# Linear-attention layer followed by a top-2 mixture-of-experts feed-forward layer

A Trainium2 kernel in raw Bass, and a series of changes to it. Each change is traced through the code, then its result is given.

Each engine runs its own instruction list: on TensorE, ScalarE and VectorE a written-out head for the first sequences, then `step` for t from 2 (from 3 on ScalarE) to `NB + 1`, in which `do` places up to three sequences at different stages. TensorE forms transposes, keys, queries, attention outputs, router logits and expert places in eight PSUM banks that are reused under several names; ScalarE and VectorE evacuate them, and the Sync and Pool queues move data. Tokens are then processed in `CHUNKS` expert chunks, with fp32 operands split into high and low parts. Semaphores order the engines, many of them counted per sequence and half (`s.n * CH + c + 1`), while short dependent runs on VectorE use chain semaphores. Several SBUF tensors are opened and closed at once so that later tensors take the same bytes.

## The inputs

The reference program's inputs, by name, type and shape:

~~~text
L0_attn_x: float32 [8, 1024, 128]
L0_attn_w_qkv: float32 [384, 128]
L0_attn_w_out: float32 [128, 128]
L0_ffn_W_router: float32 [8, 128]
L0_ffn_b_router: float32 [8]
L0_ffn_experts_inter: float32 [8, 128, 512]
L0_ffn_experts_out: float32 [8, 512, 128]
~~~

## The kernel

This version passes the check below. Parts that the changes do not touch are left out, as marked.

~~~python
from contextlib import ExitStack
import concourse.bass as bass
from concourse import mybir
F32 = mybir.dt.float32
F32R = mybir.dt.float32r
BF16 = mybir.dt.bfloat16
I32 = mybir.dt.int32
U32 = mybir.dt.uint32
ALU = mybir.AluOpType
ACT = mybir.ActivationFunctionType
AX = mybir.AxisListType
P = 128
HEADS = 16
TOP = 2
LN_EPS = 1e-5
NORM_MIN = 1e-6
ON_QUEUE = 16
HEAD_WARM = (14, 8)
FAR = 16384.0
class Seq:
    def __init__(self, n, parity, half):
        self.n, self.u, self.half = n, parity, half
    @staticmethod
    def fixed(n):
        return Seq(n, n % 2, n // 2)
# ... lines 26 to 38 left out
    def __init__(self, eng, sem, per, first=0):
        self.eng, self.sem, self.per, self.first = eng, sem, per, first
    def begin(self, b):
        self.base, self.j = (b.n - self.first) * self.per, 0
# ... lines 43 to 47 left out
    def after(self, j):
        self.eng.wait_ge(self.sem, self.base + j)
    def link(self, ins):
        self.after(self.tick(ins))
    def end(self):
        assert self.j == self.per, (self.j, self.per)
def moe_layer(nc, x, w_qkv, w_out, w_router, b_router, w_inter, w_exp_out, out):
    NB, S, D = x.shape
    E, _, I = w_inter.shape
    TILES = S // P
    CH = 2
    TC = TILES // CH
    HD = D // HEADS
    CAP = -(-NB * S * 5 // (E * 4))
    ET = CAP // P
    PAIR = 2
    NCH = ET // PAIR
    IB = I // P
    PAY = D + 2 * E
    ROWS = NB * S * TOP
    ON = D + HEADS
    AHEAD = 2
    CHUNKS = E * NCH
    KEPT = 16
    EARLY = 4
    assert D == P and CAP % P == 0 and ET % PAIR == 0 and TC * P == 512
    x_v = x.rearrange("b (p t) d -> b p t d", p=P)
    out_v = out.rearrange("b (p t) d -> b p t d", p=P)
    shares = nc.dram_tensor("shares", [ROWS, D], F32).ap()
    shares_v = shares.rearrange("(b p t) d -> b p (t d)", b=NB, p=P)
    places = nc.dram_tensor("places", [E * CAP, PAY], F32).ap()
    blank_v = places.rearrange("(e p t) c -> e p (t c)", e=E, p=P)
    places_v = places.rearrange("(e m p t) c -> e m p (t c)", e=E, m=NCH, p=P)
    w2_v = w_exp_out.rearrange("e (c p) h -> e p c h", p=P)
    with ExitStack() as ctx:
        def sb(name, shape, dt=F32):
            return ctx.enter_context(nc.sbuf_tensor(name, shape, dt))
        def sem(name):
            return ctx.enter_context(nc.semaphore(name))
        bank = [ctx.enter_context(nc.psum_tensor(f"bank{i}", [P, 512], F32)) for i in range(8)]
        ident = sb("ident", [P, P])
        ident_bf = sb("ident_bf", [P, P], BF16)
        before = sb("before", [P, P], BF16)
        ones_bf = sb("ones_bf", [P, P], BF16)
# ... lines 92 to 96 left out
        w_t = sb("w_t", [P, 4, P])
        wr_t = sb("wr_t", [P, E])
        minus_one = sb("minus_one", [P, 1])
        pair_id = sb("pair_id", [P, NB, TILES])
# ... lines 101 to 104 left out
        gt_sb = sb("gt_sb", [P, D])
        kvn = sb("kvn", [P, ON])
        nrm = sb("nrm", [P, CH, TC * HEADS])
        rnrm = sb("rnrm", [P, CH, TC * HEADS])
        logit = sb("logit", [P, TILES, E])
        top_val = sb("top_val", [P, TILES, 8])
        top_idx = sb("top_idx", [P, TILES, 8], U32)
# ... lines 112 to 130 left out
        with nc.sbuf_tensor("pair_late", [P, NB - EARLY, TILES, TOP, D], F32) as pair_late:
# ... lines 132 to 134 left out
        with nc.sbuf_tensor("x1t", [P, CH, 512], F32) as x1t:
            pass
        rt_hl = [sb(f"rt_{h}", [P, 2, PAIR * P], F32R) for h in ("hi", "lo")]
        with nc.sbuf_tensor("w_raw", [P, 4, P], F32) as w_raw:
            pass
        with nc.sbuf_tensor("short", [P, NCH, E, NB - 1], F32) as short, \
                nc.sbuf_tensor("late", [P, NCH, E], F32) as late, \
                nc.sbuf_tensor("not_full", [P, NB - 1, E], F32) as not_full, \
                nc.sbuf_tensor("last_chunk", [P, NB - 1, E], F32) as last_chunk, \
                nc.sbuf_tensor("last_of", [P, NB - 1], F32) as last_of:
            pass
        yt = sb("yt", [P, 2, PAIR * P])
        with nc.sbuf_tensor("w1", [P, E, I], F32) as w1:
            pass
        hid_hl = [sb(f"hid_{h}", [P, 2, IB, PAIR * P], F32R) for h in ("hi", "lo")]
        with nc.sbuf_tensor("empty", [P, ET, PAY], F32) as empty, \
                nc.sbuf_tensor("zeros", [P, TILES * TOP * D], F32) as zeros, \
                nc.sbuf_tensor("wr_raw", [E, P], F32) as wr_raw, \
                nc.sbuf_tensor("wr_raw_t", [P, E], F32) as wr_raw_t, \
                nc.sbuf_tensor("ones_f", [P, P], F32) as ones_f, \
                nc.sbuf_tensor("centre", [P, P], F32) as centre:
            pass
        yo = sb("yo", [P, KEPT, PAIR, D])
        with nc.sbuf_tensor("pair_early", [P, EARLY, TILES, TOP, D], F32) as pair_early:
# ... lines 159 to 213 left out
        pair_summed, out_ready, out_stored = sem("pair_summed"), sem("out_ready"), sem("out_stored")
        b_t0, b_t1, b_k, b_q, b_g, b_o0, b_o1, b_y = bank
        o_bank = [b_o0, b_o1]
        def k_bank(s, c):
            return b_o0 if c == 1 and isinstance(s.n, int) and s.n == 0 else b_k
        b_t = [b_t0, b_t1]
        GT0, KV0 = 160, 320
        POS0 = TILES * E
        def run(eng, step, first, last, loop):
            def doer(b, t, last_t):
                def do(work, k, *part, first=0):
                    if t - k >= first and last_t - k < NB:
                        work(b.shift(-k), *part)
# ... lines 227 to 248 left out
        def pair(b):
            return pair_early[:, b] if b < EARLY else pair_late[:, b - EARLY]
        def w1_bank(e):
            return b_q if e % 2 else b_k
        block = ctx.enter_context(nc.Block())
        @block.sync
        def _(sp):
            def load_x(b):
                wait(sp, x_in[b.u], b.half * ON_QUEUE)
                sp.dma_start(xs[:, b.n, :, 0:D], x_v[b.n]).then_inc(x_in[b.u], ON_QUEUE)
# ... lines 259 to 261 left out
            sp.dma_start(wr_raw[:], w_router).then_inc(w_in, ON_QUEUE)
            sp.dma_start(bias_e[:], b_router.rearrange("(a e) -> a e", a=1).to_broadcast([P, E])).then_inc(wr_in, ON_QUEUE)
            load_x(Seq.fixed(1))
            with sp.Fori(1, NB // 2) as i:
# ... lines 266 to 270 left out
            def load_w2(e):
                wait(sp, w2_lo_ready, e - 1)
                sp.dma_start(w2[:, e % 2], w2_v[e]).then_inc(w2_in[e % 2], ON_QUEUE)
# ... lines 274 to 302 left out
        def _(pool):
# ... lines 304 to 324 left out
            g.iota(number_e[:], pattern=[[0, TILES], [1, E]], base=0, channel_multiplier=0,
                   allow_small_or_imprecise_dtypes=True).then_inc(const_done, 1)
            g.iota(base_e[:], pattern=[[0, TILES], [CAP, E]], base=int(FAR), channel_multiplier=0,
                   allow_small_or_imprecise_dtypes=True).then_inc(const_done, 1)
            g.iota(pair_id[:], pattern=[[TOP * S, NB], [TOP, TILES]], base=0, channel_multiplier=TOP * TILES,
                   allow_small_or_imprecise_dtypes=True).then_inc(payload_ids, 1)
            g.iota(limit[:], pattern=[[PAIR * P, NCH]], base=PAIR * P, channel_multiplier=0,
                   allow_small_or_imprecise_dtypes=True).then_inc(limits_set, 1)
            def arrived(b):
                pool.wait_ge(sent[b], TILES * TOP * ON_QUEUE)
                pool.sem_inc(landed, 1)
# ... lines 336 to 389 left out
            def settled(c):
                pool.wait_ge(shared[c % KEPT], (c // KEPT + 1) * (PAIR * ON_QUEUE))
                pool.sem_inc(stored, 1)
# ... lines 393 to 406 left out
        def _(pe):
            mm, turn = nc.tensor.matmul, nc.tensor.transpose
            pe.wait_ge(const_done, 8)
            pe.wait_ge(w_in, 3 * ON_QUEUE)
            for c in range(4):
                turn(b_t0[:, c * P:(c + 1) * P], w_raw[:, c, :], ident[:])
            turn(b_t1[:, 0:E], wr_raw[:], ident[0:E, 0:E]).then_inc(w_turned, 1)
            def plus_one(b_out):
                mm(b_out[:].rearrange("p (k n) -> p k n", n=P), ones_bf[0:1, :],
                   ones_bf[0:1, :].rearrange("p (a n) -> p a n", a=1).to_broadcast([1, TC, P]), start=True, stop=False)
            def turn_x(s, c):
                pe.wait_ge(xn_ready, s.n * CH + (c + 1))
                wait(pe, x1t_ready[c], s.n - 1)
                for k in range(TC):
                    ins = turn(b_t[c][:, k * P:(k + 1) * P], xn[:, s.u, c * TC + k, 0:D], ident[:])
                ins.then_inc(x_turned[c], 1)
            def make_k(s, c):
# ... lines 424 to 427 left out
                plus_one(b)
                for k in range(TC):
                    ins = mm(b[:, k * P:(k + 1) * P], xt[:, c, k * P:(k + 1) * P], w_t[:, 1, :],
                             start=False, stop=(k == TC - 1))
                ins.then_inc(k_made, 1)
            def make_q(s, c):
                pe.wait_ge(xt_ready[c], s.n + 1)
                wait(pe, phiq_ready, s.n * CH + c)
                plus_one(b_q)
                mm(b_q[:], w_t[:, 0, :], xt[:, c, :], start=False, stop=True).then_inc(q_made, 1)
            def make_g(s, c):
                pe.wait_ge(phik_ready, s.n * CH + (c + 1))
                if c == 0:
                    wait(pe, kvn_ready, s.n)
                for k in range(TC):
                    ins = mm(b_g[:, 0:D + 1], phik[:, c, k * P:(k + 1) * P], xn[:, s.u, c * TC + k, :],
                             start=(c == 0 and k == 0), stop=(c == 1 and k == TC - 1))
                ins.then_inc(g_made if c else g_half, 1)
            def turn_g(s):
                pe.wait_ge(g_kept, s.n + 1)
                turn(b_g[:, GT0:GT0 + P], g_sb[:, 0:D], ident[:]).then_inc(g_turned, 1)
            def make_kv(s):
                pe.wait_ge(gt_kept, s.n + 1)
                mm(b_g[:, KV0:KV0 + P], gt_sb[:], w_t[:, 2, :], start=True, stop=True).then_inc(kv_made, 1)
            def make_o(s, c):
                if c == 0:
                    pe.wait_ge(kvn_ready, s.n + 1)
                pe.wait_ge(phiq_ready, s.n * CH + (c + 1))
                wait(pe, o_ready, s.n * CH + c)
                for k in range(TC):
                    ins = mm(o_bank[k // 2][:, (k % 2) * 256:(k % 2) * 256 + ON],
                             phiqt[:, s.u, c, k * P:(k + 1) * P], kvn[:], start=True, stop=True)
                ins.then_inc(o_made, 1)
            def turn_o(s, c):
                pe.wait_ge(o_ready, s.n * CH + (c + 1))
                wait(pe, xt_ready[c], s.n + 2, NB)
                wait(pe, x1t_ready[c], s.n)
                for k in range(TC):
                    ins = turn(b_t[c][:, k * P:(k + 1) * P], on[:, c, k * P:(k + 1) * P], ident[:])
                ins.then_inc(o_turned[c], 1)
            def make_y(s, c):
# ... lines 469 to 471 left out
                else:
                    pe.wait_ge(x1_ready, s.n * CH + 1)
                for k in range(TC):
                    ins = mm(b_y[:, k * P:(k + 1) * P], ot[:, c, k * P:(k + 1) * P], w_t[:, 3, :],
                             start=True, stop=True)
                ins.then_inc(y_made, 1)
            def turn_x1(s, c):
                pe.wait_ge(x1_ready, s.n * CH + (c + 1))
                wait(pe, ot_ready[c], s.n + 1)
                for k in range(TC):
                    ins = turn(b_t[c][:, k * P:(k + 1) * P], xs[:, s.n, c * TC + k, 0:D], ident[:])
                ins.then_inc(x1_turned[c], 1)
            def route(s, c):
                pe.wait_ge(x1t_ready[c], s.n + 1)
                if c == 0:
                    pe.wait_ge(x1_ready, s.n * CH + CH)
                    pe.wait_ge(wr_centred, 1)
                for k in range(TC):
                    j = c * TC + k
                    ins = mm(b_y[:, j * E:(j + 1) * E], x1t[:, c, k * P:(k + 1) * P], wr_t[:],
                             start=True, stop=True)
                if c == 1:
                    ins.then_inc(logits_made, 1)
            def positions(s):
                pe.wait_ge(mask_ready, s.n + 1)
                pos = b_y[:, POS0:2 * POS0].rearrange("p (t e) -> p t e", e=E)
                mm(pos, ones_bf[:], seen[:, s.n:s.n + 1, :].to_broadcast([P, TILES, E]),
                   start=True, stop=False)
                for j in range(TILES):
                    m = mask_bf[:, j:j + 1, :]
                    if j < TILES - 1:
                        mm(pos[:, j + 1:, :], ident_bf[:], m.to_broadcast([P, TILES - 1 - j, E]),
                           start=False, stop=False)
                    ins = mm(pos, before[:], m.to_broadcast([P, TILES, E]), start=False, stop=(j == TILES - 1))
                ins.then_inc(pos_made, 1)
            def centre_w1(e):
                if e == 0:
                    pe.wait_ge(w1_in, E * ON_QUEUE)
                    pe.wait_ge(centre_set, 1)
                    pe.wait_ge(phik_ready, NB * CH)
                elif e == 1:
                    pe.wait_ge(phiq_ready, NB * CH)
                wait(pe, w1_lo_ready, e - 1)
                mm(w1_bank(e)[:], centre[:], w1[:, e, :], start=True, stop=True).then_inc(w1_centred, 1)
            def count():
                pe.wait_ge(spots_ready, NB - 1)
                mm(b_g[:, 0:(NB - 1) * E], ones_bf[:], seen[:, 1:NB, :].rearrange("p b e -> p (b e)"),
                   start=True, stop=True).then_inc(counts_made, 1)
            def head():
                a, b = Seq.fixed(0), Seq.fixed(1)
                turn_x(a, 0)
                turn_x(a, 1)
                make_k(a, 0)
                make_k(a, 1)
                make_q(a, 0)
                make_g(a, 0)
                make_q(a, 1)
                make_g(a, 1)
                turn_x(b, 0)
                turn_g(a)
                turn_x(b, 1)
                make_kv(a)
                make_o(a, 0)
                make_k(b, 0)
                make_o(a, 1)
                turn_o(a, 0)
                make_y(a, 0)
                make_k(b, 1)
                turn_o(a, 1)
                make_y(a, 1)
                turn_x1(a, 0)
                make_q(b, 0)
                turn_x1(a, 1)
                route(a, 0)
                route(a, 1)
                make_g(b, 0)
                make_q(b, 1)
                make_g(b, 1)
                positions(a)
            def step(do, t):
                if t == NB + 1:
                    count()
                do(turn_g, 1)
                do(turn_x1, 2, 1, first=1)
                do(route, 2, 0, first=1)
                if t == NB + 1:
                    centre_w1(7)
                do(make_kv, 1)
                do(route, 2, 1, first=1)
                do(make_o, 1, 0)
                if t == NB:
                    centre_w1(0)
                do(turn_x, 0, 0)
                do(make_k, 0, 0)
                do(make_o, 1, 1)
                if t == NB:
                    centre_w1(1)
                do(turn_x, 0, 1)
                do(turn_o, 1, 0)
                do(positions, 2, first=1)
                if t == NB:
                    centre_w1(2)
                    centre_w1(3)
                do(make_q, 0, 0)
                do(make_k, 0, 1)
                do(make_y, 1, 0)
                do(turn_o, 1, 1)
                if t == NB:
                    centre_w1(4)
                do(make_g, 0, 0)
                do(make_y, 1, 1)
                if t == NB:
                    centre_w1(5)
                do(make_q, 0, 1)
                do(make_g, 0, 1)
                do(turn_x1, 1, 0)
                if t == NB:
                    centre_w1(6)
            for k in range(HEAD_WARM[0]):
                turn(b_o1[:, 0:P], ident[:], ident[:])
            pe.wait_ge(w_kept, 1)
            mm(b_y[:, 0:E], ones_f[:], wr_raw_t[:], start=True, stop=True).then_inc(wr_summed, 1)
            for k in range(HEAD_WARM[1]):
                turn(b_o1[:, 0:P], ident[:], ident[:])
            head()
            run(pe, step, 2, NB + 1, (NB + 2, NB + 2))
            def products(out, weights, moving):
                terms = [(w[a], x[b]) for w, x in zip(weights, moving) for a, b in ((0, 0), (0, 1), (1, 0))]
                for j, (w, x) in enumerate(terms):
                    ins = mm(out, w, x, start=(j == 0), stop=(j == len(terms) - 1))
                return ins
            def turn_rows(c):
                e, v = c % E, c % 2
                pe.wait_ge(rows_in[e], (c // E + 1) * ON_QUEUE)
                wait(pe, rt_lo_ready, c - 1)
                for k in range(PAIR):
                    ins = turn(bank[v][:, k * P:(k + 1) * P], rows[:, e, k, 0:D], ident[:])
                ins.then_inc(r_turned, 1)
            def hidden(c):
                e, v = c % E, c % 2
                if c == 0:
                    pe.wait_ge(w1_lo_ready, E)
                if c == 1:
                    pe.wait_ge(needs_set, 1)
                pe.wait_ge(rt_lo_ready, c + 1)
                for i in range(IB):
                    ins = products(bank[2 + 2 * v + i // 2][:, (i % 2) * 256:(i % 2) * 256 + PAIR * P],
                                   [[w[:, e, i * P:(i + 1) * P] for w in w1_hl]], [[r[:, v, :] for r in rt_hl]])
                    if i % 2:
                        ins.then_inc(h_made, 1)
            def expert_out(c):
                e, v = c % E, c % 2
                if c == 0:
                    pe.wait_ge(w2_lo_ready, E)
                if c == 1:
                    pe.wait_ge(places_read, NB)
                pe.wait_ge(h_lo_ready, c * 2 + 2)
                wait(pe, yo_ready, c - 1)
                products(bank[6 + v][:, 0:PAIR * P],
# ... lines 631 to 640 left out
        def _(act):
            f = nc.scalar.activation
            def first_norm(s, c):
# ... lines 644 to 646 left out
                elif isinstance(s.n, int) and s.n == 0:
                    act.wait_ge(half_normed, 1)
                    act.sem_inc(xn_ready, 1)
                    return
                for j in range(c * TC, (c + 1) * TC):
                    ins = f(xn[:, s.u, j, 0:D], xs[:, s.n, j, 0:D], ACT.Identity,
                            bias=ln[:, s.u, 9, TILES + j:TILES + j + 1], scale=ln[:, s.u, 8, TILES + j:TILES + j + 1])
                ins.then_inc(xn_ready, 1)
            def keep_xt(s, c):
                act.wait_ge(x_turned[c], s.n + 1)
                wait(act, q_made, (s.n - 1) * CH + (c + 1))
                nc.scalar.copy(xt[:, c, :], b_t[c][:]).then_inc(xt_ready[c], 1)
            def exp_k(s, c):
                act.wait_ge(k_made, s.n * CH + (c + 1))
                wait(act, phik_ready, (s.n - 1) * CH + (c + 1))
                f(kx[:, c, :], k_bank(s, c)[:], ACT.Exp, bias=minus_one[:]).then_inc(k_exp, 1)
            def exp_q(s, c):
                act.wait_ge(q_made, s.n * CH + (c + 1))
                wait(act, phiq_ready, (s.n - 1) * CH + (c + 1))
                f(qx[:, c, :], b_q[:], ACT.Exp, bias=minus_one[:]).then_inc(q_exp, 1)
            def keep_g(s):
                act.wait_ge(g_made, s.n + 1)
                wait(act, kvn_ready, s.n)
                nc.scalar.copy(g_sb[:], b_g[:, 0:D + 1]).then_inc(g_kept, 1)
            def keep_gt(s):
                act.wait_ge(g_turned, s.n + 1)
                nc.scalar.copy(gt_sb[:], b_g[:, GT0:GT0 + P]).then_inc(gt_kept, 1)
# ... lines 674 to 682 left out
            def keep_x1t(s, c):
                act.wait_ge(x1_turned[c], s.n + 1)
                wait(act, logits_made, s.n)
                nc.scalar.copy(x1t[:, c, :], b_t[c][:]).then_inc(x1t_ready[c], 1)
            def exp_logits(s):
                wait(act, mask_ready, s.n)
                act.wait_ge(shifted, s.n + 1)
                f(expo[:], expo[:], ACT.Exp).then_inc(exps, 1)
            def w1_hi(e):
                act.wait_ge(w1_centred, e + 1)
                nc.scalar.copy(w1_hl[0][:, e], w1_bank(e)[:]).then_inc(w1_hi_ready, 1)
# ... lines 694 to 697 left out
            def head():
                a, b, c = (Seq.fixed(n) for n in range(3))
                rough_root(a.shift(-AHEAD))
                first_norm(a, 0)
                keep_xt(a, 0)
                first_norm(a, 1)
                keep_xt(a, 1)
                rough_root(a.shift(1 - AHEAD))
                exp_k(a, 0)
                exp_k(a, 1)
                first_norm(b, 0)
                exp_q(a, 0)
                exp_q(a, 1)
                keep_xt(b, 0)
                first_norm(b, 1)
                keep_g(a)
                keep_gt(a)
                keep_xt(b, 1)
                exp_k(b, 0)
                keep_ot(a, 0)
                exp_k(b, 1)
                keep_ot(a, 1)
                keep_x1t(a, 0)
                exp_q(b, 0)
                keep_x1t(a, 1)
                rough_root(a)
                exp_q(b, 1)
                exp_logits(a)
                keep_g(b)
                keep_gt(b)
                first_norm(c, 0)
                keep_xt(c, 0)
                first_norm(c, 1)
                w2_hi(0)
            def step(do, t):
                do(exp_k, 1, 0)
                do(keep_xt, 1, 1)
                do(keep_ot, 2, 0)
                if t == NB + 1:
                    w1_hi(2)
                    w1_hi(3)
                do(exp_q, 1, 0)
                do(keep_ot, 2, 1)
                do(exp_k, 1, 1)
                if t == NB + 1:
                    w1_hi(4)
                    w1_hi(5)
                    w2_hi(7)
                do(exp_q, 1, 1)
                do(keep_g, 1)
                do(keep_x1t, 2, 0)
                do(rough_root, 2, first=-AHEAD)
                if t == NB + 1:
                    w1_hi(6)
                do(keep_gt, 1)
                do(keep_x1t, 2, 1)
                if t == NB + 1:
                    w1_hi(7)
                do(first_norm, 0, 0)
                do(exp_logits, 2)
                if t == NB:
                    w1_hi(0)
                    w1_hi(1)
                do(keep_xt, 0, 0)
                do(first_norm, 0, 1)
                if t <= NB:
                    w2_hi(t - 2)
# ... lines 765 to 773 left out
            def relu(c):
                v = c % 2
                for h in range(2):
                    act.wait_ge(h_made, c * 2 + h + 1)
                    if h == 0:
                        wait(act, e_made, c - 1)
                    f(hid_hl[0][:, v, 2 * h:2 * h + 2, :].rearrange("p i n -> p (i n)"), bank[2 + 2 * v + h][:],
                      ACT.Relu).then_inc(h_hi_ready, 1)
# ... lines 782 to 788 left out
        def _(dve):
# ... lines 790 to 801 left out
            o_links, choose_links, weigh_links, place_links = (
                Chain(dve, c, n) for c, n in ((o_chain, 4 * CH), (choose_chain, 4), (weigh_chain, 4), (place_chain, 4)))
            def first_stats(*numbers):
                for s in map(Seq.fixed, numbers):
                    dve.wait_ge(x_in[s.u], (s.half + 1) * ON_QUEUE)
                    for k in range(TILES):
                        ins = v.bn_stats(stats[:, s.n, TILES + k, :], xs[:, s.n, k, 0:D])
                    ins.then_inc(stats1_ready, 1)
# ... lines 810 to 836 left out
            def phi_k(s, c):
                dve.wait_ge(k_exp, s.n * CH + (c + 1))
                wait(dve, g_made if c else g_half, s.n)
                v.scalar_tensor_tensor(out=phik[:, c, :], in0=k_bank(s, c)[:], scalar=1.0, in1=kx[:, c, :],
                                       op0=ALU.max, op1=ALU.min).then_inc(phik_ready, 1)
            def phi_q(s, c):
                dve.wait_ge(q_exp, s.n * CH + (c + 1))
                wait(dve, o_made, (s.n - 1) * CH)
                v.scalar_tensor_tensor(out=phiqt[:, s.u, c, :], in0=b_q[:], scalar=1.0, in1=qx[:, c, :],
                                       op0=ALU.max, op1=ALU.min).then_inc(phiq_ready, 1)
            def mask_kv(s):
                dve.wait_ge(kv_made, s.n + 1)
                wait(dve, o_made, s.n * CH)
                v.tensor_tensor(kvn[:, 0:D], b_g[:, KV0:KV0 + P], head_mask[:].rearrange("p h j -> p (h j)"),
                                ALU.mult)
                v.tensor_scalar(kvn[:, D:ON], head_sel[:], g_sb[:, D:D + 1], None, ALU.mult).then_inc(kvn_ready, 1)
            def normalise_o(s, c):
                dve.wait_ge(o_made, s.n * CH + (c + 1))
                wait(dve, o_turned[c], s.n)
                ch = o_links
                if c == 0:
                    ch.begin(s)
                else:
                    ch.base, ch.j = s.n * ch.per, ch.per // 2
                def heads(h):
                    return slice(h * 2 * HEADS, (h + 1) * 2 * HEADS)
                floored = [ch.tick(v.tensor_scalar(
                    nrm[:, c, heads(h)].rearrange("p (k n) -> p k n", k=2),
                    o_bank[h][:].rearrange("p (k n) -> p k n", n=256)[:, :, D:ON], NORM_MIN, None, ALU.max))
                    for h in range(2)]
                inverse = []
                for h in range(2):
                    ch.after(floored[h])
                    inverse.append(ch.tick(v.reciprocal(rnrm[:, c, heads(h)], nrm[:, c, heads(h)])))
                for h in range(2):
                    ch.after(inverse[h])
                    src = o_bank[h][:].rearrange("p (k n) -> p k n", n=256)[:, :, 0:D]
                    r = rnrm[:, c, heads(h)].rearrange("p (k h a) -> p k h a", k=2, a=1)
                    ins = v.tensor_tensor(
                        on[:, c, h * 256:(h + 1) * 256].rearrange("p (k h j) -> p k h j", k=2, j=HD),
                        src.rearrange("p k (h j) -> p k h j", j=HD), r.to_broadcast([P, 2, HEADS, HD]), ALU.mult)
                ins.then_inc(o_ready, 1)
            def residual(s, c):
                dve.wait_ge(y_made, s.n * CH + (c + 1))
                half = xs[:, s.n, c * TC:(c + 1) * TC, 0:D]
                v.tensor_tensor(half, b_y[:].rearrange("p (t d) -> p t d", d=D), half, ALU.add).then_inc(x1_ready, 1)
                dve.wait_ge(x1_ready, s.n * CH + (c + 1))
                for k in range(TC):
                    ins = v.bn_stats(stats[:, s.n + AHEAD, c * TC + k, :], half[:, k, :])
                if c == CH - 1:
                    ins.then_inc(stats2_ready, 1)
            def bcast_e(m):
                return m[:].rearrange("p (a e) -> p a e", a=1).to_broadcast([P, TILES, E])
            def wide(m):
                return m.rearrange("p (t a) -> p t a", a=1).to_broadcast([P, TILES, E])
            def choose(s):
                dve.wait_ge(logits_made, s.n + 1)
                dve.wait_ge(ln_ready, s.n + (AHEAD + 1))
                ch = choose_links
                ch.begin(s)
                v.tensor_tensor(logit[:], b_y[:, 0:TILES * E].rearrange("p (t e) -> p t e", e=E),
                                wide(ln[:, s.u, 8, 0:TILES]), ALU.mult).then_inc(logits_kept, 1)
                dve.wait_ge(logits_kept, s.n + 1)
                ch.link(v.tensor_tensor(logit[:], logit[:], bcast_e(bias_e), ALU.add))
                for k in range(TILES):
                    ins = v.max(top_val[:, k, :], logit[:, k, :])
                ch.link(ins)
                v.tensor_tensor(expo[:], logit[:], top_val[:, :, 0:1].to_broadcast([P, TILES, E]),
                                ALU.subtract).then_inc(shifted, 1)
                for k in range(TILES):
                    ins = v.max_index(top_idx[:, k, :], top_val[:, k, :], logit[:, k, :])
                ch.link(ins)
                ch.link(v.tensor_tensor(
                    chosen[:], number_e[:].rearrange("p (a t) e -> p a t e", a=1).to_broadcast([P, TOP, TILES, E]),
                    top_idx[:, :, 0:TOP].rearrange("p t (k a) -> p k t a", a=1).to_broadcast([P, TOP, TILES, E]),
                    ALU.is_equal))
                ch.end()
                v.tensor_tensor(either[:], chosen[:, 0], chosen[:, 1], ALU.add)
            def weigh(s):
                dve.wait_ge(exps, s.n + 1)
                weight, number = xs[:, s.n, :, D:D + E], xs[:, s.n, :, D + E:PAY].bitcast(I32)
                ch = weigh_links
                ch.begin(s)
                summed = ch.tick(v.tensor_reduce(total[:, 0, :], expo[:], AX.X, ALU.add))
                v.tensor_tensor(number, chosen[:, 1], wide(pair_id[:, s.n, :]), ALU.add)
                ch.after(summed)
                ch.link(v.reciprocal(total[:, 1, :], total[:, 0, :]))
                ch.link(v.tensor_tensor(total[:, 2, :], total[:, 1, :], ln[:, s.u, 8, 0:TILES], ALU.mult))
                v.tensor_tensor(weight, expo[:], wide(total[:, 2, :]), ALU.mult)
                wait(dve, pos_made, s.n)
                v.scalar_tensor_tensor(out=mask_bf[:], in0=expo[:], scalar=0.0, in1=either[:],
                                       op0=ALU.is_gt, op1=ALU.mult).then_inc(mask_ready, 1)
                dve.wait_ge(mask_ready, s.n + 1)
                ch.link(v.scalar_tensor_tensor(out=base_m[:], in0=mask_bf[:], scalar=-FAR, in1=base_e[:],
                                               op0=ALU.mult, op1=ALU.add))
                ch.end()
            def find_places(s):
                dve.wait_ge(pos_made, s.n + 1)
                ch = place_links
                ch.begin(s)
                pos = b_y[:, POS0:2 * POS0].rearrange("p (t e) -> p t e", e=E)
                ch.tick(v.tensor_scalar(over[:], pos, float(CAP), FAR, ALU.is_ge, ALU.mult))
                v.tensor_tensor(place[:], pos, base_m[:], ALU.add).then_inc(places_read, 1)
                dve.wait_ge(places_read, s.n + 1)
                moved = ch.tick(v.tensor_tensor(place[:], place[:], over[:], ALU.add))
                v.tensor_reduce(taken[:], mask_bf[:].rearrange("p t e -> p e t"), AX.X, ALU.add)
                ch.after(moved)
                ch.link(v.tensor_tensor(
                    place_k[:].rearrange("p k t e -> p k (t e)"), chosen[:].rearrange("p k t e -> p k (t e)"),
                    place[:].rearrange("p (a t) e -> p a (t e)", a=1).to_broadcast([P, TOP, TILES * E]), ALU.mult))
                v.tensor_tensor(seen[:, s.n + 1], seen[:, s.n], taken[:], ALU.add)
                ch.link(v.tensor_reduce(choice[:], place_k[:], AX.X, ALU.add))
                ch.end()
                v.tensor_copy(spot[:, s.n], choice[:]).then_inc(spots_ready, 1)
            def keep_weights():
                dve.wait_ge(w_turned, 1)
                v.tensor_copy(w_t[:].rearrange("p c d -> p (c d)"), b_t0[:])
                v.tensor_copy(wr_raw_t[:], b_t1[:, 0:E])
                dve.wait_ge(const_done, 8)
                v.tensor_copy(ident_bf[:], ident[:]).then_inc(w_kept, 1)
                v.tensor_scalar(centre[:], ident[:], -1.0 / D, None, ALU.add).then_inc(centre_set, 1)
            def half_norm():
                dve.wait_ge(ln_ready, 1)
                for j in range(TC, TILES):
                    ins = v.tensor_scalar(xn[:, 0, j, 0:D], xs[:, 0, j, 0:D], ln[:, 0, 8, TILES + j:TILES + j + 1],
                                          ln[:, 0, 9, TILES + j:TILES + j + 1], ALU.mult, ALU.add)
                ins.then_inc(half_normed, 1)
            def centre_router():
                dve.wait_ge(wr_in, ON_QUEUE)
                dve.wait_ge(payload_ids, 1)
                dve.wait_ge(wr_summed, 1)
                v.scalar_tensor_tensor(out=wr_t[:], in0=b_y[:, 0:E], scalar=-1.0 / D, in1=wr_raw_t[:],
                                       op0=ALU.mult, op1=ALU.add).then_inc(wr_centred, 1)
            def head():
                a, b = Seq.fixed(0), Seq.fixed(1)
                first_stats(0)
                spread(a.shift(-AHEAD))
                keep_weights()
                newton(a.shift(-AHEAD))
                half_norm()
                first_stats(1)
                spread(a.shift(1 - AHEAD))
                newton(a.shift(1 - AHEAD))
                centre_router()
                phi_k(a, 0)
                phi_k(a, 1)
                first_stats(2)
                phi_q(a, 0)
                phi_q(a, 1)
                mask_kv(a)
                normalise_o(a, 0)
                phi_k(b, 0)
                normalise_o(a, 1)
                residual(a, 0)
                phi_k(b, 1)
                residual(a, 1)
                spread(a)
                phi_q(b, 0)
                newton(a)
                choose(a)
                phi_q(b, 1)
                weigh(a)
                find_places(a)
                first_stats(3)
            def low(out, x, hi):
                return v.tensor_tensor(out, x, hi.bitcast(F32), ALU.subtract)
            def w1_lo(e):
                dve.wait_ge(w1_hi_ready, e + 1)
                low(w1_hl[1][:, e], w1_bank(e)[:], w1_hl[0][:, e]).then_inc(w1_lo_ready, 1)
            def w2_lo(e):
                dve.wait_ge(w2_hi_ready, e + 1)
                low(w2_hl[1][:, e], w2[:, e % 2], w2_hl[0][:, e]).then_inc(w2_lo_ready, 1)
            def find_needs():
                dve.wait_ge(limits_set, 1)
                dve.wait_ge(counts_made, 1)
                v.tensor_tensor(
                    short[:], b_g[:, 0:(NB - 1) * E].rearrange("p (a b e) -> p a e b", a=1, e=E).to_broadcast([P, NCH, E, NB - 1]),
                    limit[:].rearrange("p (m a b) -> p m a b", a=1, b=1).to_broadcast([P, NCH, E, NB - 1]),
                    ALU.is_lt).then_inc(needs_chain, 1)
                dve.wait_ge(needs_chain, 1)
                v.tensor_reduce(late[:], short[:], AX.X, ALU.add).then_inc(needs_chain, 1)
                dve.wait_ge(needs_chain, 2)
                v.tensor_scalar(needs[:], late[:], 1.0, None, ALU.add).then_inc(needs_set, 1)
            def find_ends():
                v.tensor_reduce(last_chunk[:], short[:].rearrange("p m e b -> p b e m"), AX.X, ALU.add).then_inc(ends_chain, 1)
                v.memset(not_full[:, 0], 1.0)
                v.tensor_copy(not_full[:, 1:NB - 1], short[:, NCH - 1, :, 0:NB - 2].rearrange("p e b -> p b e"))
                dve.wait_ge(ends_chain, 1)
                v.tensor_scalar(last_chunk[:], last_chunk[:], 1.0, -float(E), ALU.max, ALU.mult).then_inc(ends_chain, 1)
                dve.wait_ge(ends_chain, 2)
                v.scalar_tensor_tensor(out=last_chunk[:], in0=last_chunk[:], scalar=float(CHUNKS + 1),
                                       in1=number_e[:, 0:NB - 1], op0=ALU.add, op1=ALU.add).then_inc(ends_chain, 1)
                dve.wait_ge(ends_chain, 3)
                v.tensor_tensor(last_chunk[:], last_chunk[:], not_full[:], ALU.mult).then_inc(ends_chain, 1)
                dve.wait_ge(ends_chain, 4)
                v.tensor_reduce(last_of[:], last_chunk[:], AX.X, ALU.max).then_inc(ends_chain, 1)
                dve.wait_ge(ends_chain, 5)
                v.tensor_scalar(ends[:], last_of[:], 1.0, None, ALU.max).then_inc(ends_set, 1)
            def step(do, t):
                if t == NB + 1:
                    find_needs()
                    w1_lo(6)
                do(mask_kv, 1)
                do(choose, 2, first=1)
                if t == NB + 1:
                    w1_lo(7)
                do(normalise_o, 1, 0)
                do(weigh, 2, first=1)
                do(phi_k, 0, 0)
                if t == NB:
                    w1_lo(0)
                if t == NB + 1:
                    w2_lo(7)
                    find_ends()
                do(find_places, 2, first=1)
                do(normalise_o, 1, 1)
                if t == NB:
                    w1_lo(1)
                do(residual, 1, 0)
                if t == NB:
                    w1_lo(2)
                    w1_lo(3)
                do(phi_q, 0, 0)
                do(phi_k, 0, 1)
                do(residual, 1, 1)
                do(spread, 1, first=-AHEAD)
                if t == NB:
                    w1_lo(4)
                do(phi_q, 0, 1)
                do(newton, 1, first=-AHEAD)
                if t in (2, 3):
                    first_stats(2 * t, 2 * t + 1)
                if t <= NB:
                    w2_lo(t - 2)
                if t == NB:
                    w1_lo(5)
            dve.wait_ge(ones_set, 1)
            head()
            run(dve, step, 2, NB + 1, (NB + 2, NB + 2))
            def split_rows(c):
                w = c % 2
                dve.wait_ge(rt_hi_ready, c + 1)
                low(rt_hl[1][:, w, :], bank[w][:, 0:PAIR * P], rt_hl[0][:, w, :]).then_inc(rt_lo_ready, 1)
            def relu(c):
                w = c % 2
                for h in range(2):
                    dve.wait_ge(h_hi_ready, c * 2 + h + 1)
                    hi, lo = (x[:, w, 2 * h:2 * h + 2, :].rearrange("p i n -> p (i n)") for x in hid_hl)
                    v.scalar_tensor_tensor(out=lo, in0=bank[2 + 2 * w + h][:], scalar=0.0, in1=hi.bitcast(F32),
                                           op0=ALU.max, op1=ALU.subtract).then_inc(h_lo_ready, 1)
            def weigh_out(c):
                e, w, r = c % E, c % 2, c % KEPT
                if c == 0:
                    dve.wait_ge(empty_stored, E * ON_QUEUE)
                    dve.wait_ge(zeros_stored, NB * ON_QUEUE)
                wait(dve, shared[r], c // KEPT * (PAIR * ON_QUEUE))
                dve.wait_ge(y_turned, c + 1)
                v.tensor_copy(row_tokens[:, r], rows[:, e, :, D + E + e:D + E + e + 1].rearrange("p t a -> p (t a)").bitcast(I32))
                for k in range(PAIR):
                    ins = v.tensor_scalar(yo[:, r, k, :], bank[6 + w][:, 256 + k * P:256 + (k + 1) * P],
                                          rows[:, e, k, D + e:D + e + 1], None, ALU.mult)
                ins.then_inc(yo_ready, 1)
            walk(split_rows, relu, lambda c: None, weigh_out)
# ... lines 1100 to 1105 left out
_INS = ["L0_attn_x", "L0_attn_w_qkv", "L0_attn_w_out", "L0_ffn_W_router", "L0_ffn_b_router",
        "L0_ffn_experts_inter", "L0_ffn_experts_out"]
_OUTS = [((8, 1024, 128), "float32")]
def kernel(**inputs):
# ... lines 1110 to 1115 left out
    for name in _INS:
        a = _np.ascontiguousarray(inputs[name])
        arrays[f"in_{name}_dram"] = a
        args.append(nc.dram_tensor(f"in_{name}_dram", a.shape, _mybir.dt.from_np(a.dtype), kind="ExternalInput").ap())
    for i, (shape, dtype) in enumerate(_OUTS):
        dt = _mybir.dt.from_np(_np.dtype(dtype))
        args.append(nc.dram_tensor(f"out_{i}_dram", shape, dt, kind="ExternalOutput").ap())
# ... lines 1123 to 1127 left out
~~~

## The check

Each version is built for the chip and then run in the instruction-level simulator with its race detector on. The run must end, and the outputs must be finite and agree with the reference within bounds. A version can fail by a data race (a PSUM bank conflict among them), a semaphore race, a deadlock, NaN or inf, wrong values, a read of memory that it has not written, or a refusal by the build. The simulator fills memory that was never written with NaN and refuses most reads of bytes that still belong to an earlier tile.

## Change 1, to the kernel above

~~~diff
--- before.py
+++ after.py
@@ -70,6 +70,8 @@
     CHUNKS = E * NCH
     KEPT = 16
     EARLY = 4
+    WIDE = 4
+    COLD = (2, 3, 4)
     assert D == P and CAP % P == 0 and ET % PAIR == 0 and TC * P == 512
     x_v = x.rearrange("b (p t) d -> b p t d", p=P)
     out_v = out.rearrange("b (p t) d -> b p t d", p=P)
@@ -488,7 +490,9 @@
                     pe.wait_ge(wr_centred, 1)
                 for k in range(TC):
                     j = c * TC + k
-                    ins = mm(b_y[:, j * E:(j + 1) * E], x1t[:, c, k * P:(k + 1) * P], wr_t[:],
+                    ins = mm(b_y[:, j * WIDE * E:(j + 1) * WIDE * E].rearrange("p (a e) -> p a e", e=E),
+                             x1t[:, c, k * P:(k + 1) * P],
+                             wr_t[:].rearrange("p (a e) -> p a e", a=1).to_broadcast([P, WIDE, E]),
                              start=True, stop=True)
                 if c == 1:
                     ins.then_inc(logits_made, 1)
@@ -517,6 +521,10 @@
                 pe.wait_ge(spots_ready, NB - 1)
                 mm(b_g[:, 0:(NB - 1) * E], ones_bf[:], seen[:, 1:NB, :].rearrange("p b e -> p (b e)"),
                    start=True, stop=True).then_inc(counts_made, 1)
+            def keep_clock(n, free):
+                for k in range(n):
+                    mm(free[:].rearrange("p (a n) -> p a n", n=P), ident_bf[:],
+                       ident_bf[:].rearrange("p (a n) -> p a n", a=1).to_broadcast([P, TC, P]), start=True, stop=True)
             def head():
                 a, b = Seq.fixed(0), Seq.fixed(1)
                 turn_x(a, 0)
@@ -528,6 +536,7 @@
                 make_q(a, 1)
                 make_g(a, 1)
                 turn_x(b, 0)
+                keep_clock(6, b_o1)
                 turn_g(a)
                 turn_x(b, 1)
                 make_kv(a)
@@ -547,6 +556,7 @@
                 make_g(b, 0)
                 make_q(b, 1)
                 make_g(b, 1)
+                keep_clock(4, b_o1)
                 positions(a)
             def step(do, t):
                 if t == NB + 1:
@@ -558,6 +568,8 @@
                     centre_w1(7)
                 do(make_kv, 1)
                 do(route, 2, 1, first=1)
+                if t in COLD:
+                    keep_clock(6, b_o1)
                 do(make_o, 1, 0)
                 if t == NB:
                     centre_w1(0)
@@ -568,9 +580,12 @@
                     centre_w1(1)
                 do(turn_x, 0, 1)
                 do(turn_o, 1, 0)
+                if t == NB + 1:
+                    keep_clock(10, b_o1)
                 do(positions, 2, first=1)
                 if t == NB:
                     centre_w1(2)
+                    keep_clock(5, b_t1)
                     centre_w1(3)
                 do(make_q, 0, 0)
                 do(make_k, 0, 1)
@@ -610,6 +625,7 @@
             def hidden(c):
                 e, v = c % E, c % 2
                 if c == 0:
+                    keep_clock(8, b_o1)
                     pe.wait_ge(w1_lo_ready, E)
                 if c == 1:
                     pe.wait_ge(needs_set, 1)
@@ -894,7 +910,7 @@
                 dve.wait_ge(ln_ready, s.n + (AHEAD + 1))
                 ch = choose_links
                 ch.begin(s)
-                v.tensor_tensor(logit[:], b_y[:, 0:TILES * E].rearrange("p (t e) -> p t e", e=E),
+                v.tensor_tensor(logit[:], b_y[:, 0:TILES * WIDE * E].rearrange("p (t e) -> p t e", e=WIDE * E)[:, :, 0:E],
                                 wide(ln[:, s.u, 8, 0:TILES]), ALU.mult).then_inc(logits_kept, 1)
                 dve.wait_ge(logits_kept, s.n + 1)
                 ch.link(v.tensor_tensor(logit[:], logit[:], bcast_e(bias_e), ALU.add))
~~~

The change makes `route` write each logit block `WIDE` times, makes `choose` read the first copy, and adds `keep_clock` matmuls into `b_o1` and `b_t1`. Two things are to be checked: whether every `keep_clock` write falls after the last pending read of its bank, and whether the widened logits and the `positions` columns of `b_y` are each read before the other overwrites them.

`normalise_o` reads `b_o1`, and its last instruction, which reads `o_bank[1]`, raises `o_ready`. The first `keep_clock` precedes `make_o(a, 0)`, when `b_o1` holds only warm-up transposes. The call before `positions(a)` stands behind `turn_o(a, 1)`, which waits for `o_ready` at 2. In steps 2 to 4, `turn_o(t - 2, 1)` has waited for 2(t - 2) + 2; from `t == NB + 1` on, `turn_o(7, 1)` has waited for 16. The `b_t1` call follows `route(6, 1)`, which waits for `x1t_ready[1]` at 7, raised by the copy in `keep_x1t` that empties `b_t1`. `turn_o(7, 1)` refills it afterwards.

`route` now fills columns 32j to 32j+32 of `b_y`, and `choose` takes 32t to 32t+8, the first copy. `positions` writes columns 64:128, over tiles 2 and 3. It waits for `mask_ready`, which `weigh` raises after `choose` has waited for `logits_kept`. Conversely, `route(s, 0)` waits for `x1_ready` at 2s+2 from `residual(s, 1)`, which VectorE issues after `find_places(s - 1)` and its `places_read` wait.

Verdict: it passes the check.

Result: the version passed the check.

## Change 2, on top of change 1

~~~diff
--- before.py
+++ after.py
@@ -490,9 +490,7 @@
                     pe.wait_ge(wr_centred, 1)
                 for k in range(TC):
                     j = c * TC + k
-                    ins = mm(b_y[:, j * WIDE * E:(j + 1) * WIDE * E].rearrange("p (a e) -> p a e", e=E),
-                             x1t[:, c, k * P:(k + 1) * P],
-                             wr_t[:].rearrange("p (a e) -> p a e", a=1).to_broadcast([P, WIDE, E]),
+                    ins = mm(b_y[:, j * E:(j + 1) * E], x1t[:, c, k * P:(k + 1) * P], wr_t[:],
                              start=True, stop=True)
                 if c == 1:
                     ins.then_inc(logits_made, 1)
@@ -575,6 +573,8 @@
                     centre_w1(0)
                 do(turn_x, 0, 0)
                 do(make_k, 0, 0)
+                if t == NB:
+                    keep_clock(5, b_t1)
                 do(make_o, 1, 1)
                 if t == NB:
                     centre_w1(1)
~~~

The change returns the matmul in `route` to one block of `E` columns per tile and adds `keep_clock(5, b_t1)` before `do(make_o, 1, 1)` at `t == NB`. Two things are to be checked: whether `b_t1` holds nothing still to be read when the added matmuls write it, and whether the columns of `b_y` that `choose` reads are those that `route` writes.

At `t == NB`, `turn_x1(6, 1)` fills `b_t1`, and `keep_x1t(6, 1)` copies it out and raises `x1t_ready[1]` to 7. `route(6, 1)` waits for that 7 and precedes `make_o(7, 0)`, `centre_w1(0)` and the added call on the TensorE queue. `turn_x(8, 1)` is not issued, because `do` demands `last_t - k < NB`. So `b_t1` holds nothing pending, and `turn_o(7, 1)` refills it later.

`route` now puts tile j at columns 8j to 8j+8 of `b_y`, 0:64 in all. `choose` still reads `b_y[:, 0:TILES * WIDE * E]` in blocks of `WIDE * E` = 32 and keeps the first 8. Tile 0 reads 0:8, which is right. Tile 1 reads 32:40, the logits of tile 4. Tiles 2 to 7 read from 64:72 up to 224:232, which `route` does not write; there the last writer is `make_y(s, 1)`, so they hold attention outputs of tiles 4 and 5.

All of this is ordered by `logits_made` and finite. Seven of eight tiles therefore pick experts and weights from foreign numbers, and the output is wrong.

Verdict: it gives wrong values.

Result: the version gave wrong values.

~~~text
output 0 (8, 1024, 128): relative error 6.562e-02 (under 2e-2 is asked for); farthest at (0, 1, 123): 0.11117441207170486 for -0.6234514713287354
~~~

## Change 3, on top of change 1

This one passes the check and is taken as given; later changes start from it.

~~~diff
--- before.py
+++ after.py
@@ -71,7 +71,7 @@
     KEPT = 16
     EARLY = 4
     WIDE = 4
-    COLD = (2, 3, 4)
+    COLD = (2,)
     assert D == P and CAP % P == 0 and ET % PAIR == 0 and TC * P == 512
     x_v = x.rearrange("b (p t) d -> b p t d", p=P)
     out_v = out.rearrange("b (p t) d -> b p t d", p=P)
@@ -580,8 +580,6 @@
                     centre_w1(1)
                 do(turn_x, 0, 1)
                 do(turn_o, 1, 0)
-                if t == NB + 1:
-                    keep_clock(10, b_o1)
                 do(positions, 2, first=1)
                 if t == NB:
                     centre_w1(2)
@@ -999,8 +997,11 @@
                 first_stats(2)
                 phi_q(a, 0)
                 phi_q(a, 1)
+                first_stats(3)
                 mask_kv(a)
+                first_stats(4)
                 normalise_o(a, 0)
+                first_stats(5)
                 phi_k(b, 0)
                 normalise_o(a, 1)
                 residual(a, 0)
@@ -1013,7 +1014,6 @@
                 phi_q(b, 1)
                 weigh(a)
                 find_places(a)
-                first_stats(3)
             def low(out, x, hi):
                 return v.tensor_tensor(out, x, hi.bitcast(F32), ALU.subtract)
             def w1_lo(e):
@@ -1051,21 +1051,23 @@
             def step(do, t):
                 if t == NB + 1:
                     find_needs()
+                    w2_lo(7)
                     w1_lo(6)
                 do(mask_kv, 1)
                 do(choose, 2, first=1)
                 if t == NB + 1:
                     w1_lo(7)
                 do(normalise_o, 1, 0)
+                if t == 2:
+                    first_stats(6)
                 do(weigh, 2, first=1)
                 do(phi_k, 0, 0)
                 if t == NB:
                     w1_lo(0)
-                if t == NB + 1:
-                    w2_lo(7)
-                    find_ends()
                 do(find_places, 2, first=1)
                 do(normalise_o, 1, 1)
+                if t == 2:
+                    first_stats(7)
                 if t == NB:
                     w1_lo(1)
                 do(residual, 1, 0)
@@ -1080,8 +1082,6 @@
                     w1_lo(4)
                 do(phi_q, 0, 1)
                 do(newton, 1, first=-AHEAD)
-                if t in (2, 3):
-                    first_stats(2 * t, 2 * t + 1)
                 if t <= NB:
                     w2_lo(t - 2)
                 if t == NB:
@@ -1095,6 +1095,8 @@
                 low(rt_hl[1][:, w, :], bank[w][:, 0:PAIR * P], rt_hl[0][:, w, :]).then_inc(rt_lo_ready, 1)
             def relu(c):
                 w = c % 2
+                if c == 0:
+                    find_ends()
                 for h in range(2):
                     dve.wait_ge(h_hi_ready, c * 2 + h + 1)
                     hi, lo = (x[:, w, 2 * h:2 * h + 2, :].rearrange("p i n -> p (i n)") for x in hid_hl)
~~~

## Change 4, on top of change 3

~~~diff
--- before.py
+++ after.py
@@ -556,7 +556,6 @@
                 make_g(b, 0)
                 make_q(b, 1)
                 make_g(b, 1)
-                keep_clock(4, b_o1)
                 positions(a)
             def step(do, t):
                 if t == NB + 1:
@@ -568,18 +567,20 @@
                     centre_w1(7)
                 do(make_kv, 1)
                 do(route, 2, 1, first=1)
-                if t in COLD:
-                    keep_clock(6, b_o1)
                 do(make_o, 1, 0)
                 if t == NB:
                     centre_w1(0)
                 do(turn_x, 0, 0)
                 do(make_k, 0, 0)
+                if t == NB:
+                    keep_clock(5, b_t1)
                 do(make_o, 1, 1)
                 if t == NB:
                     centre_w1(1)
                 do(turn_x, 0, 1)
                 do(turn_o, 1, 0)
+                if t == NB + 1:
+                    keep_clock(10, b_o1)
                 do(positions, 2, first=1)
                 if t == NB:
                     centre_w1(2)
~~~

The change removes the `keep_clock` calls before `positions(a)` and under `COLD`, and adds `keep_clock(5, b_t1)` at `t == NB` and `keep_clock(10, b_o1)` at `t == NB + 1`. Two things are to be checked: whether `keep_x1t` has finished with `b_t1` before the first added call, and whether `normalise_o` has finished with `b_o1` before the second.

At `t == NB`, `do(turn_x1, 2, 1, first=1)` is sequence 6: its transposes fill `b_t1`, and `keep_x1t(6, 1)` copies the bank out and raises `x1t_ready[1]` to 7. `route(6, 1)` begins with `pe.wait_ge(x1t_ready[c], s.n + 1)`, a wait for 7, and stands before `make_o(7, 0)`, `centre_w1(0)` and the first added call on TensorE. `turn_x(8, 1)` fails the test `last_t - k < NB`, so nothing refills `b_t1` in between. Its next useful writer is `turn_o(7, 1)`, behind both `b_t1` calls, and matmuls complete in program order.

`normalise_o` raises `o_ready` once per half, on its last instruction, which reads `o_bank[1]`, that is `b_o1`. After sequence 7 the count is 16. `turn_o(7, 1)` in step `NB` waits for 7 * 2 + 2 = 16, so TensorE reaches step `NB + 1` and `keep_clock(10, b_o1)` only when every read of `b_o1` has ended. No `make_o` is issued in that step. `expert_out(0)` writes bank 6 afterwards with `start=(j == 0)`, which overwrites the filler. The removed calls only take writes away.

Verdict: it passes the check.

Result: the version passed the check.
